# A change to a kernel

A Trainium2 kernel in raw Bass. Each change is traced through the code before it is run; then its result is given, and at the end why.

## The inputs

From the reference program:

~~~python
kernel_name = 'mk_decoder_preln_d1_seqx_r4_de9f5f'
~~~

The reference program's inputs, by name, type and shape:

~~~text
x: float32 [16, 128, 256]
ctx_512: float32 [16, 128, 128]
L0_attn_Wq: float32 [8, 16, 256, 64]
L0_attn_bq: float32 [8, 16, 64]
L0_attn_Wk: float32 [8, 16, 256, 64]
L0_attn_bk: float32 [8, 16, 64]
L0_attn_Wv: float32 [8, 16, 256, 64]
L0_attn_bv: float32 [8, 16, 64]
L0_attn_Wo: float32 [8, 1024, 256]
L0_attn_bo: float32 [8, 256]
L0_attn_ln1_s: float32 [8, 256]
L0_attn_ln1_b: float32 [8, 256]
L0_attn_W1: float32 [8, 256, 1024]
L0_attn_b1: float32 [8, 1024]
L0_attn_W2: float32 [8, 1024, 256]
L0_attn_b2: float32 [8, 256]
L0_attn_ln2_s: float32 [8, 256]
L0_attn_ln2_b: float32 [8, 256]
L0_xattn_Wq: float32 [256, 256]
L0_xattn_bq: float32 [256]
L0_xattn_Wk: float32 [128, 256]
L0_xattn_bk: float32 [256]
L0_xattn_Wv: float32 [128, 256]
L0_xattn_bv: float32 [256]
L0_xattn_Wo: float32 [256, 256]
L0_xattn_bo: float32 [256]
L0_ffn_gate_w: float32 [8, 256]
L0_ffn_shared_gate: float32 [512, 256]
L0_ffn_shared_up: float32 [512, 256]
L0_ffn_shared_down: float32 [256, 512]
L0_ffn_r_gate: float32 [8, 512, 256]
L0_ffn_r_up: float32 [8, 512, 256]
L0_ffn_r_down: float32 [8, 256, 512]
~~~

## The kernel

This version passes the check below. Parts that the changes do not touch are left out, as marked.

~~~python
from contextlib import ExitStack
import concourse.bass as bass
from concourse import mybir
F32 = mybir.dt.float32
F32R = mybir.dt.float32r
U32 = mybir.dt.uint32
I32 = mybir.dt.int32
ALU = mybir.AluOpType
ACT = mybir.ActivationFunctionType
AX = mybir.AxisListType
P = 128
SEQS, SEQ, D = 16, 128, 256
KD = D // P
LAYERS, HEADS, HK, F = 8, 16, 64, 1024
HC = F // P
TS = 4
TOK = TS * SEQ
TILES = SEQS // TS
# ... lines 19 to 39 left out
class CrossInputs:
    def __init__(self, nc, ctx):
        def sb(name, shape, dt=F32):
            return ctx.enter_context(nc.sbuf_tensor(name, shape, dt))
        self.EX = sb("EX", [P, 2, 6, TOK])
        self.W2S = sb("W2S", [P, HC, D])
        self.ATT = sb("ATT", [P, HC, TOK])
        self.ZG = self.ATT[:, :, :].rearrange("p (q c) t -> p q c t", c=KD)
# ... lines 48 to 54 left out
        self.x_in, self.w_in, self.bias_in, self.prep, self.v0, self.r0, self.mv = (
            ctx.enter_context(nc.semaphore(n)) for n in ("xx_in", "xw_in", "xbias_in", "xprep", "xv0", "xr0", "xmv"))
# ... lines 57 to 62 left out
    def load(self, sp, x, ctx_in, Wq, bq, Wk, bk, Wv, bv, Wo, bo):
# ... lines 64 to 69 left out
        for dst, b in ((self.BQ, bq), (self.BK, bk)):
            sp.dma_start(dst[:, :], b.rearrange("(c p) -> p c", p=P), allow_slow_non_contiguous=True).then_inc(self.bias_in, 16)
        for dst, b in ((self.BV, bv), (self.BOX, bo)):
            sp.dma_start(dst, b.unsqueeze(0).to_broadcast([P, D])).then_inc(self.bias_in, 16)
    def prepare(self, nc, dve, X, k):
        bs = XPARTS[k]
        nc.vector.tensor_tensor(X[:, bs, :], X[:, bs, :], self.XIN[:, bs, :], ALU.add).then_inc(self.prep, 1)
# ... lines 77 to 93 left out
        for kc in range(KD):
# ... lines 95 to 98 left out
    def turned_rows(self, nc, act, banks, q):
        act.wait_ge(self.zt_mm, q + 1)
        nc.scalar.copy(self.ZG[:, q, :, :], banks[:, 2 * (q % 2):2 * (q % 2) + 2, :]).then_inc(self.zg, 1)
    def router_rstd(self, nc, pool, half, bs, k):
        pool.wait_ge(self.mv, bs.stop)
        nc.gpsimd.tensor_scalar(self.RSTD[:, bs], self.MV[:, bs, 1], 1e-5, None, ALU.add).then_inc(self.v0, 1)
        pool.wait_ge(self.v0, 4 + k)
        nc.gpsimd.tensor_tensor(self.RSTD[:, bs], self.RSTD[:, bs], half[:, bs], ALU.pow).then_inc(self.r0, 1)
    def rstd(self, nc, pool, half, k):
        bs = XPARTS[k]
        pool.wait_ge(self.prep, 3 * k + 3)
        nc.gpsimd.tensor_scalar(self.RSTD[:, bs], self.MV[:, bs, 1], 1e-5, None, ALU.add).then_inc(self.v0, 1)
        pool.wait_ge(self.v0, k + 1)
        nc.gpsimd.tensor_tensor(self.RSTD[:, bs], self.RSTD[:, bs], half[:, bs], ALU.pow).then_inc(self.r0, 1)
E, FF = 8, 512
# ... lines 114 to 116 left out
class FeedForward:
    def __init__(self, nc, ctx, cross):
# ... lines 119 to 124 left out
        self.shared_in, self.routed_in, self.zero_set, self.zeroed, self.shared_out = (
            ctx.enter_context(nc.semaphore(n)) for n in ("shared_in", "routed_in", "zero_set", "zeroed", "shared_out"))
# ... lines 127 to 131 left out
class Room:
    def __init__(self, ATT, INV, H, WO, PS, Y):
        self.ATT, self.INV, self.H, self.WO, self.PS, self.Y = ATT, INV, H, WO, PS, Y
def cross_engines(nc, sem, X, ident, cross, ffn, a, room):
# ... lines 136 to 142 left out
    KX = cut(room.ATT, 3, 0, 2 * CH * SEQ).rearrange("p (c h s) -> p c h s", c=2, h=CH)
    MASK = cut(room.ATT, 3, 2 * CH * SEQ, CH * SEQ).rearrange("p (h s) -> p h s", h=CH)
    V1 = cut(room.ATT, 3, 3 * CH * SEQ, 2 * XH * (XK + 1)).rearrange("p (j h k) -> p j h k", j=2, h=XH)
    MX, RD = (cut(room.ATT, 3, 4 * CH * SEQ - 2 * (i + 1) * CH, 2 * CH).rearrange("p (c h) -> p c h", c=2) for i in range(2))
    E = cut(room.INV, 4, 0, 2 * CH * SEQ).rearrange("p (c h s) -> p c h s", c=2, h=CH)
# ... lines 148 to 153 left out
    S = room.PS[:, 2:6, :].rearrange("p (c f) t -> p c (f t)", c=2)
# ... lines 155 to 199 left out
        for kc in range(KD):
# ... lines 201 to 246 left out
        for kc in range(KD):
# ... lines 248 to 252 left out
        for kc in range(KD):
# ... lines 254 to 257 left out
        b, before, after, after2 = step(i, j)
# ... lines 259 to 285 left out
    def inputs(b, j):
        act.wait_ge(zct_mm, b + 1)
        nc.scalar.copy(ZT[:, j, :, :], A[:, 0:2 * P].rearrange("p (c t) -> p c t", c=KD)).then_inc(zct, 1)
# ... lines 289 to 300 left out
    def turned_weights(b, c):
        act.wait_ge(pt_mm, b * KD + (c + 1))
        nc.scalar.copy(ET[:, c, :, :], PT[:, :].rearrange("p (h s) -> p h s", h=CH)).then_inc(et, 1)
    def turned_output(b, j):
        act.wait_ge(ot_mm, b + 1)
        nc.scalar.copy(OT[:, j, :, :], B[:, 256:512].rearrange("p (c t) -> p c t", c=KD)).then_inc(ot, 1)
    def act_run(i, j):
        b, before, after, after2 = step(i, j)
# ... lines 309 to 330 left out
    def values(b, j):
        dve.wait_ge(v_mm, b + 1)
        nc.vector.tensor_tensor(V1[:, j, :, 0:XK], A[:, 0:D].rearrange("p (h k) -> p h k", h=XH),
                                BV[:, :].rearrange("p (h k) -> p h k", h=XH), ALU.add).then_inc(v1, 1)
# ... lines 335 to 357 left out
    def update(b):
        dve.wait_ge(p_mm, b + 1)
        dve.wait_ge(ob, b + 1)
        nc.vector.tensor_tensor(X[:, b, :], X[:, b, :], B[:, 256:512], ALU.add).then_inc(upd, 1)
# ... lines 362 to 366 left out
    def dve_run(i, j):
        b, before, after, after2 = step(i, j)
        k = 1 - j
        nc.vector.tensor_tensor(X[:, b, :], X[:, b, :], BOX[:, :], ALU.add).then_inc(ob, 1)
# ... lines 371 to 387 left out
    x.normed, x.values, x.shifted, x.update, x.statistics, x.dve_run = normed, values, shifted, update, statistics, dve_run
    x.keys = apart
    return x
def attention_stack(nc, X, ident, cross, ffn, a, cross_loads, x, Wkvq, bkvq, Wo, bo, s1, c1, W1, b1, W2, b2, s2, c2):
    with ExitStack() as ctx:
        def sb(name, shape, dt=F32):
            return ctx.enter_context(nc.sbuf_tensor(name, shape, dt))
        def sem(name):
            return ctx.enter_context(nc.semaphore(name))
# ... lines 397 to 401 left out
        EX, W2S, R, ATT = cross.EX, cross.W2S, cross.R, cross.ATT
        STAGE = sb("STAGE", [P, RING, PIECE])
# ... lines 404 to 412 left out
        XTHI = sb("XTHI", [P, KD, TOK], F32R)
        XTLO = sb("XTLO", [P, KD, TOK], F32R)
        X1HI = sb("X1HI", [P, KD, TOK], F32R)
        X1LO = sb("X1LO", [P, KD, TOK], F32R)
        H = sb("H", [P, HC, TOK])
        INV = sb("INV", [P, 2, 2, TOK])
# ... lines 419 to 434 left out
        PS = ctx.enter_context(nc.psum_tensor("PS", [P, 6, TOK], F32))
        Y = ctx.enter_context(nc.psum_tensor("Y", [P, 2 * TOK], F32))
# ... lines 437 to 447 left out
        snap, kf, wq, kv_mul, sums, stat, denom, residue, recip, xt_lo, x1_lo = (
            sem(n) for n in ("snap", "kf", "wq", "kv_mul", "sums", "stat", "denom", "residue", "recip", "xt_lo", "x1_lo"))
# ... lines 450 to 461 left out
        xa = cross_engines(nc, sem, X, ident, cross, ffn, a, Room(ATT, INV, H, WO, PS, Y))
        block = ctx.enter_context(nc.Block())
        @block.sync
        def _(sp):
# ... lines 466 to 476 left out
            def load_ln(dst, scale, bias, layer, done):
                sp.dma_start(dst[:, 0, :], scale[bass.ds(layer, 1), :].to_broadcast([P, D])).then_inc(done, 16)
                sp.dma_start(dst[:, 1, :], bias[bass.ds(layer, 1), :].to_broadcast([P, D])).then_inc(done, 16)
            def load_row(dst, b, layer, done):
                sp.dma_start(dst[:, :], b[bass.ds(layer, 1), :].to_broadcast([P, D])).then_inc(done, 16)
            def load_fm(dst, b, layer, done):
                sp.dma_start(dst[:, :], b[layer, :, :]).then_inc(done, 16)
            def load_wide(dst, w, layer, done):
                sp.dma_start(dst[:, :, :], w[layer, :, :, :]).then_inc(done, 16)
# ... lines 486 to 534 left out
            cross.load(sp, x, *cross_loads)
            xa.load_shared(z_mm)
        @block.gpsimd
        def _(pool):
            def low_part(layer, k):
                pool.wait_ge(w_hi, layer * HC + (k + 1))
                hi, lo = (w[:, k, :, :, :].rearrange("p m c n -> p (m c n)") for w in (WHI, WLO))
                nc.gpsimd.tensor_tensor(lo, STAGE[:, k % RING, :], hi.bitcast(F32), ALU.subtract).then_inc(w_lo, 1)
            def split_hidden(layer, k, first):
# ... lines 544 to 548 left out
                src = STAGE[:, s, 0:2 * KD * P]
                nc.gpsimd.tensor_tensor(hi, src, ONE[:, :].to_broadcast(src.shape), ALU.mult).then_inc(w1_hi, 1)
                pool.wait_ge(w1_hi, layer * (PIECES - HC) + (k - HC + 1))
                nc.gpsimd.tensor_tensor(lo, src, hi.bitcast(F32), ALU.subtract).then_inc(w_lo, 1)
            def rstd(out, var, eps, var_sem, var_value, done, value):
                pool.wait_ge(var_sem, var_value)
                nc.gpsimd.tensor_tensor(out, var, eps[:, 0:out.shape[1]], ALU.add).then_inc(done, 1)
                pool.wait_ge(done, 2 * value - 1)
                nc.gpsimd.tensor_tensor(out, out, HALF[:, 0:out.shape[1]], ALU.pow).then_inc(done, 1)
            nc.gpsimd.memset(ONE[:, :], 1.0)
            nc.gpsimd.memset(EPS0[:, :], 1e-5)
            nc.gpsimd.memset(EPS1[:, :], 1e-6)
            nc.gpsimd.memset(HALF[:, :], -0.5).then_inc(half_set, 1)
            pool.wait_ge(half_set, 1)
            def second_rstd(l, t):
                g = l * TILES + t
                rstd(RSTD[:, 1, :], MV[:, 1, :, 1], EPS1, mv2, 2 * g + 2, r2, g + 1)
            def scaled_input(l, t):
                g = l * TILES + t
                r = R[:, t % 2, :, :]
                pool.wait_ge(n2, g + 1)
                if t == 0:
                    pool.wait_ge(ln2_in, (l + 1) * 32)
                nc.gpsimd.tensor_tensor(r, r, bcast(LN2P[:, 0, :], TS), ALU.mult).then_inc(xn_s, 1)
                pool.wait_ge(xn_s, g + 1)
                nc.gpsimd.tensor_tensor(X[:, t * TS:(t + 1) * TS, :], r, bcast(LN2P[:, 1, :], TS),
                                        ALU.add).then_inc(xn, 1)
            def normed_input(l, t):
                second_rstd(l, t)
                scaled_input(l, t)
            def slot(l, t, load=False):
                g = l * TILES + t
                tile, more = exists(l, t) and at_least(l, t, 0), exists(l, t + 1)
                tl, tt = slot_of(l, t)
                nl, nt = slot_of(l, t + 1)
                if at_least(l, t, 2):
                    normed_input(*slot_of(l, t - 2))
                if g == LAST - 1:
                    xa.mask(y_mm)
                if load and t == TILES - 2:
# ... lines 589 to 595 stand in the diff
                        split_hidden(l + 1, k, False)
                if tile:
                    rstd(RSTD[:, 0, :], MV[:, 0, :, 1], EPS1, mv1, 2 * g + 2, r1, g + 1)
                    if load and t == TILES - 2:
                        for k in range(2, 4):
                            low_part(l + 1, k)
                    r = R[:, t % 2, :, :]
                    pool.wait_ge(n1, g + 1)
                    if tt == 0:
                        pool.wait_ge(ln1_in, (tl + 1) * 32)
# ... lines 606 to 614 stand in the diff
                        bs = slice(t * TS, (t + 1) * TS)
                        rstd(RSTD0[:, bs], MV0[:, bs, 1], EPS0, mv0, 2 * t + 2, r0, t + 1)
                if k == 0:
                    pool.wait_ge(x0, 1)
                low_part(0, k)
            pool.wait_ge(recip, PAIRS)
            for k in range(HC, PIECES):
                split_hidden(0, k, True)
            slot(0, 0)
            slot(0, 1)
            for l in range(LAYERS - 1):
                for t in range(2, TILES + 2):
                    slot(l, t, load=True)
            for t in range(2, TILES):
                slot(LAYERS - 1, t)
            cross.rstd(nc, pool, HALF, 0)
            normed_input(LAYERS - 1, TILES - 2)
            cross.rstd(nc, pool, HALF, 1)
            second_rstd(LAYERS - 1, TILES - 1)
            scaled_input(LAYERS - 1, TILES - 1)
            xa.empty_row(xn)
            cross.rstd(nc, pool, HALF, 2)
            cross.router_rstd(nc, pool, HALF, slice(0, SEQS - TS), 0)
        @block.tensor
        def _(pe):
            def split_product(out, whi, wlo, xhi, xlo):
                for kc in range(KD):
                    nc.tensor.matmul(out, whi[:, kc, :], xhi[:, kc, :], start=(kc == 0), stop=False)
                    nc.tensor.matmul(out, whi[:, kc, :], xlo[:, kc, :], start=False, stop=False)
                    ins = nc.tensor.matmul(out, wlo[:, kc, :], xhi[:, kc, :], start=False, stop=(kc == KD - 1))
                return ins
            def project(l, t, p, which):
                g = l * TILES + t
                n = g * PAIRS + p
                if p == 0 and which == 0:
                    pe.wait_ge(xt_hi, g + 1)
                    pe.wait_ge(xt_lo, g + 1)
# ... lines 652 to 656 left out
                for i in range(2):
# ... lines 658 to 661 left out
                    split_product(PS[:, bank + i, :], WHI[:, 2 * p + i, which], WLO[:, 2 * p + i, which],
                                  XTHI, XTLO).then_inc(done, 1)
# ... lines 664 to 673 left out
            def down(w, src, blocks, chunks=range(HC)):
                for b in blocks:
                    for c in chunks:
                        ins = nc.tensor.matmul(Ytm[:, b, :], src[:, c, b * P:(b + 1) * P], w[:, c, :],
# ... lines 678 to 702 left out
            def slot(l, t):
# ... lines 704 to 714 left out
                if tile:
# ... lines 716 to 720 left out
                    down(WO, ATT, (0, 2), range(HC - 2))
                    pe.wait_ge(att, g * PAIRS + 4)
                    down(WO, ATT, (0, 2), range(HC - 2, HC))
                pair(1, 0, 2, 1)
                if tile:
                    down(WO, ATT, (1, 3)).then_inc(y_mm, 1)
# ... lines 727 to 793 left out
        def _(act):
            def high_parts(layer, ks):
                for k in ks:
                    act.wait_ge(staged[k % RING], staged_value(layer, k))
                    if not (type(layer) is int and layer == 0):
                        act.wait_ge(v_mm, layer * TILES * HC + (k + 1 - HC))
                    nc.scalar.copy(WHI[:, k, :, :, :].rearrange("p m c n -> p (m c n)"),
                                   STAGE[:, k % RING, :]).then_inc(w_hi, 1)
            def clip_keys(l, t, p):
                g = l * TILES + t
                n, b = g * PAIRS + p, p % 2
                if t == 0 and b == 0:
# ... lines 806 to 809 left out
                    nc.scalar.add(BUP[:, :, cs], BA[:, :, cs], 1.0)
# ... lines 811 to 835 left out
            def weigh(l, t, p, parts=range(2 * TS)):
# ... lines 837 to 843 left out
                for k in parts:
                    i, s = k // TS, k % TS
                    ss = slice(s * SEQ, (s + 1) * SEQ)
                    ins = nc.scalar.activation(ATT[:, 2 * p + i, ss], INV[:, b, i, ss], ACT.Identity,
# ... lines 848 to 851 left out
                nc.scalar.preload_act_table_set("natural_log_exp_and_others")
            def input_hi(j):
                act.wait_ge(xt_mm, j + 1)
                nc.scalar.copy(XTHI[:, :, :], PS[:, KB:KB + 2, :]).then_inc(xt_hi, 1)
            def gelu_down(biased, done, value):
                act.wait_ge(biased, value)
                nc.scalar.activation(T[:, :, :], T[:, :, :], ACT.Gelu_apprx_tanh).then_inc(done, 1)
            def hidden(l, t, g, between, before):
                if t == 0:
                    act.wait_ge(b1_in, (l + 1) * 16)
                for m in range(HC):
                    act.wait_ge(h_mm, g * HC + (m + 1))
                    nc.scalar.activation(H[:, m, :], PS[:, QB + m % 4, :], ACT.Gelu_apprx_tanh,
                                         bias=B1[:, m:m + 1]).then_inc(h_act, 1)
                    if m == 2 and before:
                        gelu_down(z_b, z_act, g)
                    if between is not None:
                        weigh(*between, (m,))
            def slot(l, t, load=False):
                g = l * TILES + t
                tl, tt = slot_of(l, t)
                nl, nt = slot_of(l, t + 1)
                tile, more = exists(l, t) and at_least(l, t, 0), exists(l, t + 1)
                before = at_least(l, t, 1) and exists(l, t - 1)
                first = type(l) is int and g < 0
                if tile:
                    attention_tables()
                    invert(tl, tt, 3)
                if first:
                    high_parts(0, range(2, 4))
                if more:
                    clip_keys(nl, nt, 0)
                    clip_queries(nl, nt, 0)
                if tile:
                    weigh(tl, tt, 3)
                if first:
                    high_parts(0, range(4, 6))
# ... lines 889 to 895 stand in the diff
                    clip_queries(nl, nt, 1)
                    weigh(nl, nt, 0)
                if tile:
                    gelu_down(y_b, y_act, g + 1)
                if first:
                    high_parts(0, range(6, HC))
                if more:
                    if tile:
                        attention_tables()
                    clip_keys(nl, nt, 2)
                    clip_queries(nl, nt, 2)
                    invert(nl, nt, 1)
                    if load and t == TILES - 2:
                        high_parts(l + 1, range(2, 4))
                    clip_keys(nl, nt, 3)
# ... lines 911 to 918 stand in the diff
                    nc.scalar.preload_act_table(ACT.Gelu_apprx_tanh)
                if before and not tile:
                    gelu_down(z_b, z_act, g)
                if exists(l, t + 2):
                    input_hi(g + 2)
                if tile:
                    hidden(tl, tt, g, (nl, nt, 2) if more else None, before)
                elif more:
                    weigh(nl, nt, 2)
            attention_tables()
            high_parts(0, range(2))
            input_hi(0)
            slot(0, -1)
            slot(0, 0)
            slot(0, 1)
            for l in range(LAYERS - 1):
                for t in range(2, TILES + 2):
                    slot(l, t, load=True)
            for t in range(2, TILES):
                slot(LAYERS - 1, t)
            act.wait_ge(cross.bias_in, 64)
            xa.inputs(0, 0)
            xa.qk(0, 0)
            xa.inputs(1, 1)
            xa.weights(0, 0)
            for b in range(SEQS):
                xa.act_run(b // 2, b % 2)
                if b == 0:
                    gelu_down(z_b, z_act, LAST)
            xa.turned_output(SEQS - 1, 1)
            cross.turned_rows(nc, act, PS[:, 2:6, :], 2)
        @block.vector
        def _(dve):
            def by_seq(ap):
                return ap.rearrange("p c (b s) -> p (c b) s", b=TS)
            def features(l, t, p):
                n, b = (l * TILES + t) * PAIRS + p, p % 2
                dve.wait_ge(ex, n + 1)
                nc.vector.tensor_scalar(EX[:, b, 2:4, :], EX[:, b, 2:4, :], -1.0, 1.0, ALU.add, ALU.add).then_inc(snap, 1)
# ... lines 958 to 960 left out
                for i in range(2):
                    c = 2 * p + i
                    nc.vector.scalar_tensor_tensor(EX[:, b, 2 + i, :], PS[:, KB + i, :], BUP[:, 0, c:c + 1],
                                                   EX[:, b, 2 + i, :], ALU.add, ALU.max).then_inc(kf, 1)
                nc.vector.tensor_scalar(EX[:, b, 4:6, :], EX[:, b, 4:6, :], -1.0, 1.0, ALU.add, ALU.add).then_inc(snap, 1)
                dve.wait_ge(snap, 2 * n + 2)
                for i in range(2):
                    c = 2 * p + i
                    nc.vector.scalar_tensor_tensor(EX[:, b, 4 + i, :], PS[:, QB + i, :], BUP[:, 2, c:c + 1],
                                                   EX[:, b, 4 + i, :], ALU.add, ALU.max).then_inc(wq, 1)
            def sums_of(l, t, p, normed1=None, biased2=None):
                n, b = (l * TILES + t) * PAIRS + p, p % 2
                for i in range(2):
# ... lines 974 to 976 left out
                    nc.vector.scalar_tensor_tensor(EX[:, b, i, :], PS[:, VB + i, :], BA[:, 1, c:c + 1],
                                                   EX[:, b, 2 + i, :], ALU.add, ALU.mult).then_inc(kv_mul, 1)
# ... lines 979 to 983 left out
                nc.vector.tensor_reduce(SUMS[:, b, :], by_seq(EX[:, b, 0:4, :]), AX.X, ALU.add).then_inc(sums, 1)
            def denominators(l, t, p):
# ... lines 986 to 994 left out
                nc.vector.tensor_tensor(q, q, spread(ES[:, b, :], SEQ), ALU.add).then_inc(denom, 1)
# ... lines 996 to 1010 left out
            def input_lo(j):
                dve.wait_ge(xt_hi, j + 1)
                nc.vector.tensor_tensor(XTLO[:, :, :], PS[:, KB:KB + 2, :], XTHI[:, :, :].bitcast(F32),
                                        ALU.subtract).then_inc(xt_lo, 1)
# ... lines 1015 to 1018 left out
            def biased(mm, value, bias, bias_in, layer, t, free, done):
# ... lines 1020 to 1024 left out
                nc.vector.tensor_tensor(T[:, :, :], Ytm[:, :, :], bcast(bias[:, :], TS), ALU.add).then_inc(done, 1)
            def residual(w, value, gelu, add, res):
                dve.wait_ge(gelu, value)
                nc.vector.tensor_tensor(R[:, w, :, :], T[:, :, :], add, ALU.add).then_inc(res, 1)
# ... lines 1029 to 1160 left out
                    dve.wait_ge(cross.r0, 2)
                if b == 10:
                    dve.wait_ge(cross.r0, 3)
                xa.dve_run(b // 2, b % 2)
                if b == SEQS - TS + 1:
                    dve.wait_ge(cross.r0, 4)
                    cross.router_rows(nc, X, 0)
                if b == SEQS - TS + 2:
                    cross.router_rows(nc, X, 1)
                if b == SEQS - TS + 3:
                    cross.router_rows(nc, X, 2)
                if b == 0:
                    dve.wait_ge(xn, LAST - 1)
                    cross.prepare(nc, dve, X, 1)
                if b == 1:
                    residual(1, LAST, z_act, R[:, 1, :, :], res2)
                    statistics(1, LAST, mv2, res2, 1)
                if b == 2:
                    normed(1, LAST, mv2, r2, n2, 1)
                if b == 5:
                    dve.wait_ge(xn, LAST)
                    cross.prepare(nc, dve, X, 2)
            xa.update(SEQS - 1)
            xa.statistics(SEQS - 1)
class ExpertInputs:
    def __init__(self, nc, ctx, cross, ffn, EID, PSX):
        def sb(name, shape, dt):
            return ctx.enter_context(nc.sbuf_tensor(name, shape, dt))
        def sem(name):
            return ctx.enter_context(nc.semaphore(name))
        self.SHI, self.SLO = (sb(n, [P, 2, KD, FF], F32R) for n in ("SGUHI", "SGULO"))
        self.ZHI, self.ZLO = (sb(n, [P, 2, KD, TOK], F32R) for n in ("ZGHI", "ZGLO"))
        self.HI, self.LO = (self.SHI, self.ZHI), (self.SLO, self.ZLO)
        self.XTHI, self.XTLO = (sb(n, [P, 2, KD, P], F32R) for n in ("XTUHI", "XTULO"))
        self.XU = cross.ATT[:, 2, :].rearrange("p (j d) -> p j d", j=2)
        self.WGU, self.rows_in, self.routed_in, self.EID, self.PSX = ffn.WGU, ffn.rows_in, ffn.routed_in, EID, PSX
# ... lines 1197 to 1210 stand in the diff
        e = nc.scalar.value_load(self.EID[0:1, bass.ds(u, 1)], min_val=0, max_val=E - 1)
# ... lines 1212 to 1218 stand in the diff
        e = nc.vector.value_load(self.EID[0:1, bass.ds(u, 1)], min_val=0, max_val=E - 1)
        nc.vector.tensor_tensor(self.LO[u % 2][:, m, :, :], self.WGU[:, e, m, :, :],
# ... lines 1221 to 1227 stand in the diff
        EID = ctx.enter_context(nc.sbuf_tensor("EID", [P, RT], I32))
        ROW = ctx.enter_context(nc.sbuf_tensor("ROW", [P, SEQS], U32))
        PSX = ctx.enter_context(nc.psum_tensor("PSX", [P, 8, 512], F32))
        first = ExpertInputs(nc, ctx, cross, ffn, EID, PSX)
        route(nc, X, ident, cross, cross.rows, ffn, EID, ROW, PSX, out, a, first)
        experts(nc, ident, cross, ffn, EID, PSX, out, first)
def route(nc, X, ident, cross, ZN, ffn, EID, ROW, PSX, out, a, first):
    with ExitStack() as ctx:
        def sb(name, shape, dt=F32):
            return ctx.enter_context(nc.sbuf_tensor(name, shape, dt))
        def sem(name):
            return ctx.enter_context(nc.semaphore(name))
        SGUHI, SGULO, ZGHI, ZGLO = first.SHI, first.SLO, first.ZHI, first.ZLO
        ex = cross.EX[:, :, :, :].rearrange("p b i t -> p (b i t)")
        def behind_rows(first, n, a):
            first += SEQS * ROW_W
            return ex[:, first:first + n].rearrange("p (x a) -> p x a", a=a)
        SGS = behind_rows(0, 2 * TOK, TOK)
# ... lines 1246 to 1252 stand in the diff
        BEFORE, ONES = (r[:, 2 * TS * D - (k + 1) * P:2 * TS * D - k * P] for k in range(2))
        IOTU = ffn.ZERO[:, 0:RT * E].rearrange("p (u e) -> p u e", e=E)
        HALF, MXL, SC, IDX, POSF = (ffn.ZERO[:, RT * E + k * SEQS:RT * E + (k + 1) * SEQS] for k in range(5))
        MV, RSTD = cross.MV, cross.RSTD
        ZG = [cross.ZG[:, q, :, :] for q in range(TILES)]
        HS = cross.W2S[:, :, :].rearrange("p c d -> p (c d)").rearrange("p (c t) -> p c t", c=FC)
        NT = sb("NT", [P, E])
        START = sb("START", [P, E + 1])
        EIDF = sb("EIDF", [P, RT])
        RB = sb("RB", [P, E])
        SGU, SD, GT = ffn.SGU, ffn.SD, ffn.GT
        consts, before_set, half_set, xs, scattered, token = (
            sem(n) for n in ("rconsts", "before_set", "rhalf_set", "rxs", "scattered", "rtoken"))
        zn, zt_mm, zg = cross.zn, cross.zt_mm, cross.zg
        lg_mm, pre_mm, g_mm, u_mm, o_mm = (
            sem(n) for n in ("lg_mm", "pre_mm", "rg_mm", "ru_mm", "ro_mm"))
        lt_mm, lt, eid = sem("lt_mm"), sem("lt"), sem("eid")
        zg_hi, zg_lo, sgu_hi, sgu_lo, sc, sg = (
            sem(n) for n in ("zg_hi", "zg_lo", "sgu_hi", "sgu_lo", "sc", "rsg"))
        step, oh, row, mxl, hs, upd = (
            sem(n) for n in ( "rstep", "roh", "rrow", "rmxl", "rhs", "rupd"))
        block = ctx.enter_context(nc.Block())
        @block.sync
        def _(sp):
            def rows(w):
                return w.rearrange("(c p) n -> p c n", p=P)
            for e in range(a["L0_ffn_r_gate"].shape[0]):
                for m, n in enumerate(("gate", "up")):
                    sp.dma_start(ffn.WGU[:, e, m, :, :], rows(a["L0_ffn_r_" + n][e, :, :])).then_inc(ffn.routed_in, 16)
                sp.dma_start(ffn.WD[:, e, :, :], rows(a["L0_ffn_r_down"][e, :, :])).then_inc(ffn.routed_in, 16)
            for q in range(TILES):
                if q == TILES - 1:
                    sp.wait_ge(scattered, 16 * SEQS)
                    for u in range(2):
                        first.load(sp, u)
                sp.wait_ge(upd, q + 1)
# ... lines 1289 to 1324 left out
        def _(pe):
            def logits(q):
# ... lines 1327 to 1329 left out
                for kc in range(KD):
                    ins = nc.tensor.matmul(PSX[0:E, q % 2, :], GT[:, kc, :], ZG[q][:, kc, :], start=(kc == 0),
                                           stop=(kc == KD - 1))
                ins.then_inc(lt_mm, 1)
            def turn_logits(q):
                pe.wait_ge(lt, q + 1)
                for b in range(TS):
                    s = q * TS + b
                    ins = nc.tensor.transpose(PSX[:, 6, s * E:(s + 1) * E], LT[:, q % 2, b * P:(b + 1) * P],
                                              ident[0:E, 0:E])
                ins.then_inc(lg_mm, 1)
            def gate_up(q, c):
# ... lines 1342 to 1346 left out
                for m, (done, read) in enumerate(((g_mm, sg), (u_mm, hs))):
                    if n >= 2:
                        pe.wait_ge(read, n - 1)
                    out = PSX[:, 2 + 2 * (c % 2) + m, :]
# ... lines 1351 to 1356 left out
            def counts():
# ... lines 1358 to 1360 left out
                nc.tensor.matmul(PSX[:, 7, 0:P], BEFORE[:, :], ohs, start=True, stop=True)
                nc.tensor.matmul(PSX[:, 7, P:2 * P], ONES[:, :], ohs, start=True, stop=True).then_inc(pre_mm, 1)
            def down(q):
# ... lines 1364 to 1366 left out
                for b in range(TS):
                    for c in range(FC):
                        ins = nc.tensor.matmul(PSX[:, b // 2, b % 2 * D:(b % 2 + 1) * D],
# ... lines 1370 to 1377 left out
            cross.turn_rows(nc, pe, PSX[:, 2:6, :], ident, TILES - 1)
# ... lines 1379 to 1390 left out
                if q + 1 < TILES:
                    for c in range(1, FC):
                        gate_up(q + 1, c)
                if q == TILES - 2:
                    for u in range(2):
                        first.turn(nc, pe, ident, u)
            pe.wait_ge(first.routed_in, 16 * 3 * E)
        @block.scalar
        def _(act):
            act.wait_ge(ffn.shared_in, 64)
            def high(q):
                act.wait_ge(zg, q + 1)
                if q >= 2:
                    act.wait_ge(u_mm, (q - 1) * FC)
                nc.scalar.copy(ZGHI[:, q % 2, :, :], ZG[q]).then_inc(zg_hi, 1)
            def logits(q):
                act.wait_ge(lt_mm, q + 1)
                if q >= 2:
                    act.wait_ge(lg_mm, q - 1)
                nc.scalar.copy(LT[:, q % 2, :], PSX[0:E, q % 2, :]).then_inc(lt, 1)
            for q in range(TILES - 1):
                logits(q)
                nc.scalar.copy(*((SGUHI[:, q, :, :], SGU[:, q, :, :]) if q < 2 else (ZGHI[:, 0, :, :], ZG[0]))
                               ).then_inc(sgu_hi if q < 2 else zg_hi, 1)
            cross.turned_rows(nc, act, PSX[:, 2:6, :], TILES - 1)
            logits(TILES - 1)
            high(1)
            act.wait_ge(mxl, 1)
            nc.scalar.activation(SC[:, :], MXL[:, :], ACT.Sigmoid).then_inc(sc, 1)
            for n in range(TILES * FC):
                c = n % FC
                act.wait_ge(g_mm, n + 1)
                if n >= 2:
                    act.wait_ge(hs, n - 1)
                else:
                    act.wait_ge(lg_mm, TILES - 1 + n)
# ... lines 1427 to 1441 stand in the diff
            cross.router_rows(nc, X, TILES - 1)
            steps = [0]
            def gated(q, c):
                n = q * FC + c
                dve.wait_ge(sg, n + 1)
                dve.wait_ge(u_mm, n + 1)
                if c == 0 and q > 0:
                    dve.wait_ge(o_mm, q)
                nc.vector.tensor_tensor(HS[:, c, :], SGS[:, c % 2, :], PSX[:, 3 + 2 * (c % 2), :],
                                        ALU.mult).then_inc(hs, 1)
            def then(ins):
                steps[0] += 1
                ins.then_inc(step, 1)
                dve.wait_ge(step, steps[0])
            dve.wait_ge(sgu_hi, 2)
            for m in range(2):
                nc.vector.tensor_tensor(SGULO[:, m, :, :], SGU[:, m, :, :], SGUHI[:, m, :, :].bitcast(F32),
                                        ALU.subtract).then_inc(sgu_lo, 1)
            def low(q):
                dve.wait_ge(zg_hi, q + 1)
                nc.vector.tensor_tensor(ZGLO[:, q % 2, :, :], ZG[q], ZGHI[:, q % 2, :, :].bitcast(F32),
                                        ALU.subtract).then_inc(zg_lo, 1)
            for q in range(2):
                low(q)
            dve.wait_ge(consts, 1)
            dve.wait_ge(lg_mm, TILES)
            then(nc.vector.tensor_copy(LG[:, :, :], PSX[:, 6, 0:P].rearrange("p (b e) -> p b e", e=E)))
            nc.vector.tensor_reduce(MXL[:, :], LG[:, :, :], AX.X, ALU.max).then_inc(mxl, 1)
            dve.wait_ge(mxl, 1)
            then(nc.vector.tensor_tensor(PICK[:, :, :], LG[:, :, :], spread(MXL[:, :], E), ALU.is_lt))
            then(nc.vector.scalar_tensor_tensor(PICK[:, :, :], PICK[:, :, :], float(E), IOTE[:, :, :], ALU.mult, ALU.add))
            then(nc.vector.tensor_reduce(IDX[:, :], PICK[:, :, :], AX.X, ALU.min))
            nc.vector.tensor_tensor(OH[:, :, :], IOTE[:, :, :], spread(IDX[:, :], E), ALU.is_equal).then_inc(oh, 1)
# ... lines 1475 to 1484 stand in the diff
            for e in range(E):
                then(nc.vector.tensor_tensor(START[:, e + 1:e + 2], START[:, e:e + 1], NT[:, e:e + 1], ALU.add))
            then(nc.vector.tensor_tensor(PAST[:, :, :], bcast(START[:, 1:E + 1], RT), IOTU[:, :, :], ALU.is_le))
            then(nc.vector.tensor_reduce(EIDF[:, :], PAST[:, :, :], AX.X, ALU.add))
            nc.vector.tensor_scalar(EID[:, :], EIDF[:, :], float(E - 1), None, ALU.min).then_inc(eid, 1)
            gated(0, 3)
            then(nc.vector.tensor_scalar(RB[:, :], START[:, 0:E], float(P), None, ALU.mult))
            then(nc.vector.tensor_tensor(POS[:, :, :], BASE[:, 0:SEQS, :], bcast(RB[:, :], SEQS), ALU.add))
            then(nc.vector.tensor_tensor(POS[:, :, :], POS[:, :, :], PSX[:, 7, 0:P].rearrange("p (b e) -> p b e", e=E),
                                         ALU.add))
            dve.wait_ge(oh, 1)
            then(nc.vector.tensor_tensor(POS[:, :, :], POS[:, :, :], OH[:, :, :], ALU.mult))
            then(nc.vector.tensor_reduce(POSF[:, :], POS[:, :, :], AX.X, ALU.add))
            nc.vector.tensor_copy(ROW[:, :], POSF[:, :]).then_inc(row, 1)
            def added(q):
                dve.wait_ge(o_mm, q + 1)
                for b in range(2):
                    x2 = X[:, q * TS + 2 * b:q * TS + 2 * b + 2, :]
                    ins = nc.vector.tensor_tensor(x2, x2, PSX[:, b, :].rearrange("p (s d) -> p s d", s=2), ALU.add)
                ins.then_inc(upd, 1)
            for q in range(1, TILES):
                for c in range(FC):
                    gated(q, c)
                    if c == 0:
                        added(q - 1)
# ... lines 1510 to 1522 stand in the diff
            return ctx.enter_context(nc.sbuf_tensor(name, shape, dt))
        def sem(name):
            return ctx.enter_context(nc.semaphore(name))
        WGU, WD = ffn.WGU, ffn.WD
        XTUHI, XTULO, EHI, ELO = first.XTHI, first.XTLO, first.HI, first.LO
        xt_mm, xt_hi, xt_lo, e_hi, e_lo = first.xt_mm, first.xt_hi, first.xt_lo, first.e_hi, first.e_lo
        SG = cross.ATT[:, 0:2, :]
        ex = cross.EX[:, :, :, :].rearrange("p b i t -> p (b i t)")
        AT = ex[:, 0:2 * FC * P].rearrange("p (j c t) -> p j c t", j=2, c=FC)
        OU = ex[:, 2 * FC * P:2 * FC * P + 2 * D].rearrange("p (j d) -> p j d", j=2)
        AC = ex[:, 2 * FC * P + 2 * D:2 * FC * P + 2 * D + 2 * FF].rearrange("p (j f) -> p j f", j=2)
        TOKEN = sb("TOKEN", [P, RT])
        token_in = sem("token_in")
        stored = [sem(f"stored{j}") for j in range(2)]
        g_mm, u_mm, at_mm, o_mm = (sem(n) for n in ("g_mm", "u_mm", "at_mm", "o_mm"))
        sg, ac, at, ou = (
            sem(n) for n in ("sg", "ac", "at", "ou"))
        PAIRS = RT // 2
        block = ctx.enter_context(nc.Block())
        @block.sync
        def _(sp):
            def load(i, j):
                u = 2 * i + j
                sp.wait_ge(xt_mm, u - 1)
                first.load(sp, u)
            sp.dma_start(TOKEN[:, :], ffn.rows_in[:, D].rearrange("(u p) -> p u", p=P), allow_slow_non_contiguous=True
                         ).then_inc(token_in, 16)
            for i in range(1, PAIRS):
                for j in range(2):
                    load(i, j)
            load(PAIRS, 0)
        @block.gpsimd
        def _(pool):
            tokens = out.rearrange("b s d -> (b s) d")
            pool.wait_ge(token_in, 16)
            pool.wait_ge(ffn.shared_out, 16 * TILES)
            for u in range(RT):
                pool.wait_ge(ou, u + 1)
                pool.indirect_dma_start(out=tokens, out_offset=bass.IndirectOffsetOnAxis(TOKEN[:, u:u + 1].bitcast(U32), 0),
                                        in_=OU[:, u % 2, :], in_offset=None, bounds_check=SEQS * P - 1, oob_is_err=False,
                                        compute_op=ALU.add).then_inc(stored[u % 2], 16)
# ... lines 1564 to 1566 left out
        def _(pe):
            def turn_input(i, j):
                first.turn(nc, pe, ident, 2 * i + j)
            def gate_up(i, j):
                u = 2 * i + j
                pe.wait_ge(xt_lo, u + 1)
                for m, done in enumerate((g_mm, u_mm)):
# ... lines 1574 to 1576 left out
                    out = PSX[:, 2 * m + j, :]
# ... lines 1578 to 1583 left out
            def turn_hidden(i, j):
# ... lines 1585 to 1588 left out
                for c in range(FC):
                    ins = nc.tensor.transpose(PSX[:, 4, c * P:(c + 1) * P], AC[:, j, c * P:(c + 1) * P], ident[:, :])
                ins.then_inc(at_mm, 1)
            def down(i, j):
# ... lines 1593 to 1597 left out
                for c in range(FC):
                    ins = nc.tensor.matmul(PSX[:, 5 + 2 * j, 0:D], AT[:, j, c, :], WD[:, e, c, :], start=(c == 0),
# ... lines 1600 to 1619 left out
        def _(act):
            def high(i, j, m):
                u = 2 * i + j
                act.wait_ge((g_mm, u_mm)[m], u - 1)
                first.high(nc, u, m)
            def input_hi(i, j):
                first.input_hi(nc, act, 2 * i + j)
            def silu(i, j):
                u = 2 * i + j
                act.wait_ge(g_mm, u + 1)
                nc.scalar.activation(SG[:, j, :], PSX[:, j, :], ACT.Silu).then_inc(sg, 1)
            def evac_hidden(i, j):
                act.wait_ge(at_mm, 2 * i + (j + 1))
                nc.scalar.copy(AT[:, j, :, :], PSX[:, 4, :].rearrange("p (c t) -> p c t", c=FC)).then_inc(at, 1)
            def pair(i, more):
                evac_hidden(i, 0)
                silu(i, 1)
                if more:
                    high(i + 1, 1, 0)
                input_hi(i + 1, 0)
                if more:
                    high(i + 1, 1, 1)
                evac_hidden(i, 1)
                silu(i + 1, 0)
                if more:
                    high(i + 2, 0, 0)
                    input_hi(i + 1, 1)
                    high(i + 2, 0, 1)
            silu(0, 0)
            high(1, 0, 0)
            high(1, 0, 1)
# ... lines 1651 to 1655 left out
        def _(dve):
            def low(i, j, m):
                first.low(nc, dve, 2 * i + j, m)
            def input_lo(i, j):
                first.input_lo(nc, dve, 2 * i + j)
            def product(i, j):
# ... lines 1662 to 1664 left out
                nc.vector.tensor_tensor(AC[:, j, :], SG[:, j, :], PSX[:, 2 + j, :], ALU.mult).then_inc(ac, 1)
            def result(i, j, first):
# ... lines 1667 to 1670 left out
                nc.vector.tensor_copy(OU[:, j, :], PSX[:, 5 + 2 * j, 0:D]).then_inc(ou, 1)
            def pair(i, first, more):
                product(i, 1)
                input_lo(i + 1, 0)
                if more:
                    low(i + 1, 1, 0)
                    low(i + 1, 1, 1)
                result(i, 0, first)
                product(i + 1, 0)
                if more:
                    input_lo(i + 1, 1)
                    low(i + 2, 0, 0)
                    low(i + 2, 0, 1)
                result(i, 1, first)
            product(0, 0)
            low(1, 0, 0)
            low(1, 0, 1)
# ... lines 1688 to 1696 left out
        ident_set = ctx.enter_context(nc.semaphore("ident_set"))
# ... lines 1698 to 1705 left out
        cross = CrossInputs(nc, ctx)
# ... lines 1707 to 1744 left out
~~~

## The check

Each version is built for the chip and then run in the instruction-level simulator with its race detector on. The run must end, and the outputs must be finite and agree with the reference within bounds. A version can fail by a data race, a semaphore race, a deadlock, NaN or inf, wrong values, a read of memory that it has not written, or a refusal by the build. The simulator fills memory that was never written with NaN and refuses most reads of bytes that still belong to an earlier tile. The race detector takes semaphore waits and drains, with what follows from them, as order. Queue order serves between TensorE's matmuls and transposes, except in the row-tile case below; on another engine it does not order a compute instruction's write after an earlier compute instruction's read, whatever the distance. It also counts as data races, when nothing orders them, two engines on one PSUM bank and 32-partition quadrant, reads included; two matmuls from different row tiles of one tiling mode into one bank and quadrant; and two Pool instructions in which different Q7 cores both read or both write the same 16 partitions, the cores being counted from each operand's start partition. A wait on an engine's compute instruction covers its earlier compute instructions. Most reads of SBUF or PSUM bytes last written under another tensor's name are refused, padding included.

## Change 1, to the kernel above

~~~diff
--- before.py
+++ after.py
@@ -589,7 +589,7 @@
                     for k in range(2):
                         low_part(l + 1, k)
                 if load and t == TILES - 1:
-                    for k in range(6, HC):
+                    for k in range(4, HC):
                         low_part(l + 1, k)
                 if load and t == TILES:
                     for k in range(HC, PIECES):
@@ -606,9 +606,6 @@
                     nc.gpsimd.tensor_tensor(r, r, bcast(LN1P[:, 0, :], TS), ALU.mult).then_inc(x1_s, 1)
                     pool.wait_ge(x1_s, g + 1)
                     nc.gpsimd.tensor_tensor(r, r, bcast(LN1P[:, 1, :], TS), ALU.add).then_inc(x1, 1)
-                if load and t == TILES - 2:
-                    for k in range(4, 6):
-                        low_part(l + 1, k)
             for k in range(HC):
                 if k == 0 or k == 2:
                     for t in range(TILES)[:1] if k == 0 else range(1, TILES):
@@ -889,7 +886,7 @@
                 if load and t == TILES - 2:
                     high_parts(l + 1, range(2))
                 if load and t == TILES - 1:
-                    high_parts(l + 1, range(6, HC))
+                    high_parts(l + 1, range(4, HC))
                 if more:
                     clip_keys(nl, nt, 1)
                     invert(nl, nt, 0)
@@ -911,8 +908,6 @@
                     clip_queries(nl, nt, 3)
                     weigh(nl, nt, 1)
                     invert(nl, nt, 2)
-                    if load and t == TILES - 2:
-                        high_parts(l + 1, range(4, 6))
                 if tile:
                     act.wait_ge(x1t_mm, g + 1)
                     nc.scalar.copy(X1HI[:, :, :], PS[:, KB:KB + 2, :]).then_inc(x1_hi, 1)
@@ -1197,14 +1192,16 @@
         self.xu_in = [sem(f"xu_in{j}") for j in range(2)]
         self.xt_mm, self.xt_hi, self.xt_lo, self.e_hi, self.e_lo = (
             sem(n) for n in ("uxt_mm", "uxt_hi", "uxt_lo", "e_hi", "e_lo"))
+    def turned(self, u):
+        return self.PSX[:, 7 if u == 1 else 6, 0:D]
     def load(self, sp, u):
         sp.dma_start(self.XU[:, u % 2, :], self.rows_in[bass.ds(u * P, P), 0:D]).then_inc(self.xu_in[u % 2], 16)
     def turn(self, nc, pe, ident, u):
         pe.wait_ge(self.xu_in[u % 2], 16 * (u // 2) + 16)
-        if u > 0:
+        if u > 1:
             pe.wait_ge(self.xt_lo, u)
         for kc in range(KD):
-            ins = nc.tensor.transpose(self.PSX[:, 6, kc * P:(kc + 1) * P], self.XU[:, u % 2, kc * P:(kc + 1) * P],
+            ins = nc.tensor.transpose(self.turned(u)[:, kc * P:(kc + 1) * P], self.XU[:, u % 2, kc * P:(kc + 1) * P],
                                       ident[:, :])
         ins.then_inc(self.xt_mm, 1)
     def high(self, nc, u, m):
@@ -1212,7 +1209,7 @@
         nc.scalar.copy(self.HI[u % 2][:, m, :, :], self.WGU[:, e, m, :, :]).then_inc(self.e_hi, 1)
     def input_hi(self, nc, act, u):
         act.wait_ge(self.xt_mm, u + 1)
-        nc.scalar.copy(self.XTHI[:, u % 2, :, :], self.PSX[:, 6, 0:D].rearrange("p (c t) -> p c t", c=KD)
+        nc.scalar.copy(self.XTHI[:, u % 2, :, :], self.turned(u).rearrange("p (c t) -> p c t", c=KD)
                        ).then_inc(self.xt_hi, 1)
     def low(self, nc, dve, u, m):
         dve.wait_ge(self.e_hi, 2 * u + (m + 1))
@@ -1221,7 +1218,7 @@
                                 self.HI[u % 2][:, m, :, :].bitcast(F32), ALU.subtract).then_inc(self.e_lo, 1)
     def input_lo(self, nc, dve, u):
         dve.wait_ge(self.xt_hi, u + 1)
-        nc.vector.tensor_tensor(self.XTLO[:, u % 2, :, :], self.PSX[:, 6, 0:D].rearrange("p (c t) -> p c t", c=KD),
+        nc.vector.tensor_tensor(self.XTLO[:, u % 2, :, :], self.turned(u).rearrange("p (c t) -> p c t", c=KD),
                                 self.XTHI[:, u % 2, :, :].bitcast(F32), ALU.subtract).then_inc(self.xt_lo, 1)
 def mixture(nc, X, ident, out, cross, ffn, a):
     with ExitStack() as ctx:
@@ -1246,7 +1243,9 @@
         LT = SGS[0:E, :, :]
         LG, PICK, OH, TOTS, POS, IOTE = (behind_rows(2 * TOK + k * P, P, E) for k in range(6))
         IOT128 = behind_rows(2 * TOK + 6 * P, P, SEQS)
-        BASE = behind_rows(2 * TOK, (SEQS + 1) * E, E)
+        SUMA = behind_rows(2 * TOK, (8 + SEQS) * E, E)
+        SUMB = cross.ATT[:, 0, 0:(8 + SEQS) * E].rearrange("p (x a) -> p x a", a=E)
+        BASE = SUMA[:, 7:8 + SEQS, :]
         MORE = behind_rows(2 * TOK + 4 * P, P, SEQS)
         PAST = behind_rows(2 * TOK + 3 * P, RT * E, E)
         r = cross.R[:, :, :, :].rearrange("p w b d -> p (w b d)")
@@ -1427,15 +1426,14 @@
                 nc.scalar.activation(SGS[:, c % 2, :], PSX[:, 2 + 2 * (c % 2), :], ACT.Silu).then_inc(sg, 1)
                 if c == 0 and 0 < n // FC < TILES - 1:
                     high(n // FC + 1)
+            for u in range(2):
+                first.input_hi(nc, act, u)
             act.wait_ge(first.routed_in, 16 * 3 * E)
             act.wait_ge(u_mm, TILES * FC)
             act.wait_ge(eid, 1)
-            for m in range(2):
-                first.high(nc, 0, m)
             for u in range(2):
-                first.input_hi(nc, act, u)
-            for m in range(2):
-                first.high(nc, 1, m)
+                for m in range(2):
+                    first.high(nc, u, m)
         @block.vector
         def _(dve):
             dve.wait_ge(cross.r0, 5)
@@ -1475,10 +1473,11 @@
             gated(0, 0)
             gated(0, 1)
             dve.wait_ge(pre_mm, 1)
-            then(nc.vector.tensor_copy(TOTS[:, :, :], PSX[:, 7, P:2 * P].rearrange("p (b e) -> p b e", e=E)))
-            then(nc.vector.memset(BASE[:, 0, :], 0.0))
-            for b in range(SEQS):
-                then(nc.vector.tensor_tensor(BASE[:, b + 1, :], BASE[:, b, :], TOTS[:, b, :], ALU.add))
+            nc.vector.memset(SUMA[:, 0:8, :], 0.0)
+            then(nc.vector.memset(SUMB[:, 0:8, :], 0.0))
+            then(nc.vector.tensor_copy(SUMA[:, 8:, :], PSX[:, 7, P:2 * P].rearrange("p (b e) -> p b e", e=E)))
+            for src, dst, d in ((SUMA, SUMB, 1), (SUMB, SUMA, 2), (SUMA, SUMB, 4), (SUMB, SUMA, 8)):
+                then(nc.vector.tensor_tensor(dst[:, 8:, :], src[:, 8:, :], src[:, 8 - d:8 - d + SEQS, :], ALU.add))
             gated(0, 2)
             then(nc.vector.tensor_tensor(MORE[:, :, :], spread(BASE[:, SEQS, :], SEQS), IOT128[:, :, :], ALU.is_gt))
             then(nc.vector.tensor_reduce(NT[:, :], MORE[:, :, :], AX.X, ALU.add))
@@ -1510,13 +1509,12 @@
                     if c == 1 and q + 1 < TILES:
                         low(q + 1)
             dve.wait_ge(eid, 1)
-            for m in range(2):
-                first.low(nc, dve, 0, m)
             for u in range(2):
                 first.input_lo(nc, dve, u)
+            for u in range(2):
+                for m in range(2):
+                    first.low(nc, dve, u, m)
             added(TILES - 1)
-            for m in range(2):
-                first.low(nc, dve, 1, m)
 def experts(nc, ident, cross, ffn, EID, PSX, out, first):
     with ExitStack() as ctx:
         def sb(name, shape, dt=F32):
~~~

### Trace

1. The hunks, in the diff's order.
 - Pool, slot `t == TILES - 1`: `low_part(l + 1, k)` now covers k = 4..7. It touches STAGE, WHI, WLO, `w_hi`, `w_lo`.
 - Pool, end of the tile part at `t == TILES - 2`: `low_part` for k = 4, 5 is removed.
 - ACT, slot `TILES - 1`: `high_parts(l + 1, range(4, HC))`; at `TILES - 2` the `range(4, 6)` call is removed. It touches STAGE, WHI, `w_hi`, `v_mm`, `staged`.
 - `turned(u)`: PSX bank 7 for u = 1, else bank 6. `turn` now waits `xt_lo` only for u > 1. `input_hi` and `input_lo` read the new place.
 - SUMA is a [P, 24, 8] view in EX, SUMB a [P, 24, 8] view in `ATT[:, 0, 0:192]`, and BASE is rows 7..23 of SUMA.
 - ACT tail of `route`: both `input_hi` come before the `routed_in`, `u_mm` and `eid` waits, then `high` in order (0,0),(0,1),(1,0),(1,1).
 - DVE: the 16-step prefix sum becomes two memsets, a copy and four adds.
 - DVE tail: both `input_lo`, then four `low`, then `added(TILES - 1)`.

2. Weight pieces. The order of k on ACT stays 0,1 / 2,3 / 4..7, and so does the order on Pool, so `w_hi` and `w_lo` still mean the same piece at each value. For k = 4 ACT waits `v_mm >= (l+1)*32 + 4 + 1 - 8`, that is, 5 chunks of tile 3 of layer l. Those are products of the look-ahead in slot `TILES - 2`, so the later placement only makes the wait easier.

3. Can the later placement deadlock? The next layer's pair 2 is first clipped in slot `TILES - 1` by `clip_keys(nl, nt, 2)`, which follows `high_parts(l + 1, range(4, HC))` on ACT. Pool takes `low_part` 4..7 in the same slot, each waiting `w_hi >= (l+1)*8 + k + 1`. ACT raises `w_hi` piece by piece, waiting only `staged` and `v_mm`. If staging of piece k waits for the low part of piece k - RING, that low part is earlier on Pool and its high part earlier on ACT, so no cycle forms for any ring size. Pool already stopped at this place for k = 6, 7. The SP loader's interleaving with other loads is left out, so it cannot be checked; no printed line makes it circular.

4. Bank 7 and `turn(1)`. Is the DVE's last route read of bank 7 over when PE transposes into it? That read is POS adding `PSX[:, 7, 0:P]`, under `then`, so DVE waits on it before ROW is written with `row`. XU[1] is loaded only after `sp.wait_ge(scattered, 16 * SEQS)`, and the scatter needs ROW. PE waits `xu_in[1] >= 16`. The Pool line consuming `row` is left out, but the scatter's offsets come from those positions, and bank 6 already hung on the same chain. The earlier `TOTS` read, now the SUMA copy, is before POS.

5. Does `turn(1)` without `xt_lo >= 1` hurt `turn(0)`? u = 0 uses bank 6 and XU[0]; u = 1 uses bank 7 and XU[1]. ACT may read bank 6 for u = 0 while PE writes bank 7, and DVE may read bank 6 while ACT reads bank 7: different banks. For u = 2, bank 6 again, PE waits `xt_lo >= 2`, which covers `input_lo(0)` and, through `xt_hi`, both ACT reads. For u = 3 it waits 3. These close.

6. Bank 7 is also `PSX[:, 5 + 2 * j, 0:D]` for j = 1 in `down`. Can `down(0, 1)` overwrite the turned input of u = 1 too early? `gate_up(0, 1)` waits `xt_lo >= 2` on the same PE queue, so both readers of bank 7 are done, and the down product follows from that gate product. `down(0, 0)` uses bank 5. Route's own `gate_up` uses banks 2..5 and `down` banks 0, 1. No collision.

7. ACT's early `input_hi`. XTHI is its own allocation, first written here. `xt_mm >= 1` and `>= 2` come from PE after `gate_up(3, c)`, whose `sg` needs ACT gave in its 16-trip loop, and whose `hs` needs come from `gated(2, 2)` to `gated(3, 1)`. DVE reaches `input_lo(0)` after all `gated`, waits `xt_hi >= 1`, and PE no longer needs `xt_lo` for u = 1. `added(3)` waits `o_mm >= 4`, from `down(3)` after the turns, which needs nothing from the moved `low` calls. No cycle.

8. `first.low` for u = 1 now precedes `added(TILES - 1)`. It writes ZGLO. Is PE finished reading it? DVE waits `e_hi >= 3`; ACT incremented that after `act.wait_ge(u_mm, TILES * FC)` = 16, so all shared gate and up matmuls are over. The same chain covers SGULO for u = 0, and `routed_in` for WGU. ACT's rewrite of ZGHI is behind `u_mm >= 16` too, which implies DVE's low parts through PE's need for them. `e_hi` order is unchanged, matching `2 * u + (m + 1)` = 1, 2, 3, 4.

9. SUMA layout, relative to 2*TOK: SUMA is 0..192; LG 0..128, PICK 128..256, OH 256..384, POS 512..640, IOTE 640..768, IOT128 768..896. SUMA covers LG and half of PICK. LG's reads are the MXL reduction and PICK; PICK's last read is the IDX reduction under `then`. All are waited for before the memset. OH, needed later for POS and by PE's counts, starts at 256 and is untouched. PAST and MORE lie at 384 and 512.

10. SUMB aliases `ATT[:, 0, 0:192]`, which is ZG[0] chunk 0. Who still reads ZG[0]? PE `logits(0)`: DVE waited `lg_mm >= 4`, later on PE. ACT's copy to ZGHI[0]: DVE waited `zg_hi >= 1` in `low(0)`, which also covers ACT's earlier write of ZG[0]. DVE's own `low(0)` read: the Trainium skill says DVE issue does not make same-engine data dependences safe by itself, and the check wants order for write after read. The `then` on the LG copy waits `step >= 1`, issued after `low(0)`, so the read is covered. The operands of `gate_up` are in left-out lines, but it is fed by ZGHI and ZGLO with their semaphores.

11. Is XU, `ATT[:, 2, :]`, or ZG[3], `ATT[:, 6:8]`, touched by SUMB? No: only chunk 0. Later SG writes `ATT[:, 0, :]` in `experts`, after `g_mm`, hence after `xt_lo`, which DVE raises after all the sums.

12. The sums by hand. Rows 0..7 of both are zero; row 8+b of SUMA is T[b]. d = 1 reads rows 7..22 into SUMB: T[b]+T[b-1]. d = 2 reads 6..21 into SUMA: windows of 4. d = 4 reads 4..19: windows of 8 in SUMB. d = 8 reads 0..15: windows of 16 in SUMA. The result ends in SUMA. BASE[0] = row 7 = 0, BASE[b] = T[0]+...+T[b-1], and BASE[16] = row 23 is the total. Counts stay small integers, exact in fp32.

13. Neighbours of the new DVE lines. The SUMA memset is unwaited, but the next `then` memset's wait covers it. The copy writes rows 8..23, disjoint from the zeros. Every add waits on the previous one before reading or overwriting. Shapes are [P, 16, 8] throughout, with one PSUM input in the copy. SUMB rows 6, 7 and the rest are written before any read, under ATT's name.

14. Weighing. The riskiest new access is SUMB over ZG[0], closed by `dve.wait_ge(lg_mm, TILES)`, `zg_hi` and the first `then`; next is bank 7 for u = 1, closed by `xu_in` behind `scattered` and by `xt_lo >= 2`. What remains is the unseen SP staging order. The forecast is a pass.

Verdict before the run: it passes the check (chance of passing: 90 in 100).

### Result

The version passed the check. It also gave the right result on a Trainium2 chip.

## Why change 1 passed

A near version failed with a data race:

~~~text
PsumBankConflict: PSUM bank conflict (core 0): Activation READ(PSX) and the earlier PE WRITE(PSX) both use PSUM bank 6, partitions 0-31, and nothing orders them: the earlier instruction is PE instruction #9790 and engine Activation is only synchronized with PE instructions through #9788.
Prior Instruction I-24260 :  PE Matmult out=[dt.float32@PSX_set+3456:[[4096, 128], [1, 128]]] in=[dt.float32@ident_set:[[128, 128], [1, 128]], dt.float32@ATT_set+1408:[[4096, 128], [1, 128]]] start_tensor_calc=True stop_tensor_calc=True is_transpose=True tile_size=(128, 128) tile_position=(0, 0)  update:S[uxt_mm]++1
[cut]
~~~

From that version to this one:

~~~diff
--- before.py
+++ after.py
@@ -1194,5 +1194,5 @@
             sem(n) for n in ("uxt_mm", "uxt_hi", "uxt_lo", "e_hi", "e_lo"))
     def turned(self, u):
-        return self.PSX[:, 6, u % 2 * D:(u % 2 + 1) * D]
+        return self.PSX[:, 7 if u == 1 else 6, 0:D]
     def load(self, sp, u):
         sp.dma_start(self.XU[:, u % 2, :], self.rows_in[bass.ds(u * P, P), 0:D]).then_inc(self.xu_in[u % 2], 16)
@@ -1200,5 +1200,5 @@
         pe.wait_ge(self.xu_in[u % 2], 16 * (u // 2) + 16)
         if u > 1:
-            pe.wait_ge(self.xt_lo, u - 1)
+            pe.wait_ge(self.xt_lo, u)
         for kc in range(KD):
             ins = nc.tensor.transpose(self.turned(u)[:, kc * P:(kc + 1) * P], self.XU[:, u % 2, kc * P:(kc + 1) * P],
~~~

The easiest place to break is the pair of early transposes: `first.turn(nc, pe, ident, u)` runs for u = 0 and 1 with no `xt_lo` wait on either, because `turn` waits only `if u > 1`. What keeps this right is `return self.PSX[:, 7 if u == 1 else 6, 0:D]`: ACT may read bank 6 for u = 0 while PE writes bank 7. For u = 2, bank 6 is reused only after `xt_lo >= 2`; for u = 3, after 3.

The near version put both halves in bank 6, at `u % 2 * D`. The message names PE #9790, output `PSX_set+3456` = 6*512 + 256 + 128 and input `ATT_set+1408` = 2*512 + 256 + 128: the second transpose of u = 1. ACT's read, likely `input_hi` for u = 0, had waited only `xt_mm >= 1`, which reaches #9788. Disjoint columns do not help: the check and the Trainium skill's PSUM page both count collisions per bank and 32-partition quadrant. The near version's weaker wait `u - 1` would also not by itself hold `turn(2)` behind `input_lo(1)` in bank 6; whether an earlier `gate_up` wait on PE does so depends on left-out lines (not run separately).

Bank 7 is free by then: XU is loaded behind `scattered`, and `down` for j = 1 follows a `gate_up` that waits `xt_lo >= 2`.

The trace in hindsight. The forecast was right. Step 5 decided it: different banks for u = 0 and 1, then `xt_lo >= 2` and 3 for bank 6. Steps 4 and 6 close the old and later uses of bank 7, and steps 9 to 12 close the prefix sums; their offsets, row ranges and window sizes recount correctly. Step 3 rested on left-out staging order, step 4 on the left-out Pool line that consumes `row`, and step 10 on left-out `gate_up` operands. The pass settles these doubts for the simulator; the chip run shows only a right result there.

To carry over. When a wait between two PSUM writes is dropped so that the second overlaps the first's readers, check that the two outputs lie in different banks, not just different columns, and that the next reuse of each bank waits for its last reader.
